# A change to a kernel

A Trainium2 kernel in raw Bass. Each change is traced through the code before it is run; then its result is given, and at the end why.

## The kernel

This version passes the check below. Parts that the changes do not touch are left out, as marked.

~~~python
import concourse.bass as bass
from concourse import mybir
from contextlib import ExitStack
F32 = mybir.dt.float32
BF16 = mybir.dt.bfloat16
I32 = mybir.dt.int32
ALU = mybir.AluOpType
ACT = mybir.ActivationFunctionType
P = 128
def sweep(eng, count, unroll, stages, reach=2):
    def static_step(s):
        for lag, stage in stages:
            if 0 <= s - lag < count:
                stage(s - lag, (s - lag) % unroll, (s - lag) // unroll)
    turns = (count - 1) // unroll
    first = -(-(max(lag for lag, _ in stages) + reach) // unroll)
    for s in range(first * unroll):
        static_step(s)
    with eng.Fori(first, turns) as i:
        for u in range(unroll):
            for lag, stage in stages:
                stage(i * unroll + (u - lag), (u - lag) % unroll, i if u >= lag else i - 1)
    for s in range(turns * unroll, count + max(lag for lag, _ in stages)):
        static_step(s)
def apart(eng):
    eng.nop(nofuse=True)
def later(item, n):
    return not isinstance(item, int) or item >= n
def gnn_kernel(nc, x_in, src_in, dst_in, ea_in, rule_in, w0_in, bias_in, beta_in, w1_in, a_in, out):
    N, D = x_in.shape
    E = src_in.shape[0]
    PH = rule_in.shape[0]
    DB = D // PH
    HD = a_in.shape[0] // 2
    H = D // HD
    GB = 4
    GE = GB * P
    RING = 8
    NG = -(-E // (GE * RING)) * RING
    NB = NG * GB
    CT = -(-NB // P)
    FULL = E // P
    NT = -(-N // P)
    LAST = N - (NT - 1) * P
    NBAT = -(-NT // GB)
    assert NT % GB == 1 and (NT // GB) % 2 == 0 and NG % RING == 0
    TW = D + 2 * H
    BIG = 2.0 ** 126
    NOWHERE = -100000
    EPS = 1e-5
# ... lines 51 to 56 stand in the diff
        def sb(name, shape, dt=F32):
            return ctx.enter_context(nc.sbuf_tensor(name, shape, dt))
        def sem(name):
            return ctx.enter_context(nc.semaphore(name))
        def sems(name, n):
            return [sem(f"{name}{i}") for i in range(n)]
        h_dram = nc.dram_tensor("h_dram", [N, D], F32, kind="Internal").ap()
        wx_dram = nc.dram_tensor("wx_dram", [N + WIN, TW], F32, kind="Internal").ap()
        flag_dram = nc.dram_tensor("flag_dram", [NB * P + P], BF16, kind="Internal").ap()
        blk_dram = nc.dram_tensor("blk_dram", [2, CT * P], I32, kind="Internal").ap()
        ident = sb("ident", [P, P])
        iota_i = sb("iota_i", [P, P], I32)
        iota_f = sb("iota_f", [P, P])
# ... lines 70 to 75 stand in the diff
        beta = sb("beta", [P, 1])
        bias_row = sb("bias_row", [1, D])
# ... lines 78 to 82 left out
        w1_aug = sb("w1_aug", [P, TW])
# ... lines 84 to 89 left out
        packed = sb("packed", [1, CT * P // GB], I32)
        part = sb("part", [1, CT * P // GB], I32)
# ... lines 92 to 115 stand in the diff
        flags = sb("flags", [P, 2, HALF * GE + 1], BF16)
        window = sb("window", [P, RING, GB, H])
        score = sb("score", [P, 2, GE])
        run_max = sb("run_max", [P, 2, GE])
        seg_max = sb("seg_max", [P, 2, GE])
        diff = sb("diff", [P, 2, GE])
        drop = sb("drop", [P, RING])
        scale = sb("scale", [P, RING])
# ... lines 124 to 127 left out
        onehotT = sb("onehotT", [P, 2, GE])
# ... lines 129 to 142 stand in the diff
        base_found = sem("base_found")
        key_rows = sem("key_rows")
        src_rows = sem("src_rows")
        table_T = sem("table_T")
        table_out = sem("table_out")
# ... lines 148 to 152 left out
        a_made = sem("a_made")
# ... lines 154 to 176 stand in the diff
        fin_out = sem("fin_out")
        out_stored = sems("out_stored", 2)
        def layer_sems(k):
            return dict(
                listed=sems(f"listed{k}_", 2),
                flagged=sems(f"flagged{k}_", 2),
                loaded=sems(f"loaded{k}_", RING),
# ... lines 184 to 199 left out
                merged=sem(f"merged{k}"),
                factored=sem(f"factored{k}"),
# ... lines 202 to 214 stand in the diff
        def offsets(eng, g):
            word = eng.value_load(packed[0:1, bass.ds(g, 1)], min_val=0, max_val=(WIN - P) * (1 + OFF + OFF * OFF))
# ... lines 217 to 219 left out
        @block.sync
# ... lines 221 to 233 stand in the diff
            for flat, tile in ((dst_in, dst_i), (src_in, src_i)):
# ... lines 235 to 239 left out
            sp.dma_start(prev_i[0:1, 0, 1:P], dst_in[0:P - 1].rearrange("(a e) -> a e", a=1)).then_inc(edges_in, 16)
            sp.dma_start(prev_i[1:P, 0, :], rows(dst_in, P - 1, P - 1)).then_inc(edges_in, 16)
            sp.dma_start(prev_i[:, 1:ct, :], dst_in[P * P - 1:ct * P * P - 1].rearrange("(t c e) -> c t e", c=P, e=P)
                         ).then_inc(edges_in, 16)
# ... lines 244 to 249 stand in the diff
            for i in range(PH):
# ... lines 251 to 255 left out
            for h in range(H):
                with nc.allow_non_contiguous_dma(reason="a vector of 32 numbers onto partitions"):
# ... lines 258 to 264 stand in the diff
                    sp.dma_start(h_dram[bass.ds(b * GE, GE), :].rearrange("(t p) d -> p t d", p=P),
                                 hn[:, u, :, :]).then_inc(h_stored[u], 16)
            sweep(sp, NBAT, 2, [(0, store_h)])
            sp.wait_ge(const_ready, 1)
# ... lines 269 to 314 left out
            sp.wait_ge(table_out, 2 * CT)
# ... lines 316 to 319 left out
            sweep_edges(sp, [(0, load0), (1, flags0)])
# ... lines 321 to 333 stand in the diff
                    load_lists(g, s, use, L1)
                if later(g, RING):
# ... lines 336 to 338 left out
                for b in range(GB):
                    sp.dma_start(window[:, s, b, :], wx_dram[bass.ds(first + offset[b], P), D + H:TW]).then_inc(L1["windowed"][s], 16)
# ... lines 341 to 360 left out
        def _(pool):
            pool.memset(dst_i[:, CT - 1, :], NOWHERE).then_inc(pads_in, 1)
            pool.memset(prev_i[:, :, :], NOWHERE).then_inc(pads_in, 1)
            pool.memset(src_i[:, CT - 1, :], 0).then_inc(pads_in, 1)
            pool.memset(ident[:, :], 0.0).then_inc(self_pool, 1)
# ... lines 366 to 413 stand in the diff
                base = sum(loads0(q) for q in range(s, min(g, NG) if isinstance(g, int) else 0, RING))
                want = 16 * (base + loads0(g)) if isinstance(g, int) else 16 * (use + 1)
# ... lines 416 to 418 left out
                for b in range(GB):
                    pool.indirect_dma_start(msg[:, s, b, 0:D], None, h_dram,
# ... lines 421 to 429 stand in the diff
                    pool.wait_ge(L1["multiplied"], g - (RING - 1))
                apart(pool)
                for b in range(GB):
                    pool.indirect_dma_start(msg[:, s, b, :], None, wx_dram,
# ... lines 434 to 466 stand in the diff
                if isinstance(g, int) and g == 0:
                    if read_out is not None:
                        act.wait_ge(read_out, 2 * NBAT)
                    act.activation(acc[:, :, 0:WIN], sums[:, par, :, :], ACT.Copy).then_inc(k["merged"], 1)
# ... lines 471 to 475 left out
                act.activation(carried[:, :], acc[:, :, bass.ds(node, 1)].rearrange("p k a -> p (k a)"), ACT.Copy,
                               scale=scale[:, s:s + 1]).then_inc(k["acts"], 1)
                act.wait_ge(k["acts"], g)
                apart(act)
                act.activation(acc[:, 0, bass.ds(node, 1)], sums[:, par, 0, 0:1], ACT.Identity,
                               bias=carried[:, 0:1])
                act.activation(acc[:, 1, bass.ds(node, 1)], sums[:, par, 1, 0:1], ACT.Identity,
                               bias=carried[:, 1:2])
                act.activation(acc[:, :, bass.ds(node + 1, WIN - 1)], sums[:, par, :, 1:WIN], ACT.Copy
# ... lines 485 to 491 stand in the diff
                    act.wait_ge(L0["shifted"], g - 1)
                act.activation(score[:, s % 2, :], bank[s % 2][:, :], ACT.Copy, scale=beta[:, 0:1]
                               ).then_inc(L0["scored"], 1)
            def weigh0(g, s, use):
# ... lines 496 to 501 left out
                act.activation(scale[:, s:s + 1], drop[:, s:s + 1], ACT.Exp).then_inc(L0["factored"], 1)
            def merge0(g, s, use):
                merge(g, s, use, L0, None)
# ... lines 505 to 535 stand in the diff
                    act.wait_ge(L1["summed"], g - (WGT - 1))
                act.activation(wgt[:, s % WGT, :, :].rearrange("p b (h d) -> p (b h) d", h=H),
                               logit_d[:, s % 2, :].rearrange("p (k a) -> p k a", a=1).to_broadcast([P, GB * H, HD]),
                               ACT.Exp).then_inc(L1["weighed"], 1)
                act.activation(scale[:, s:s + 1], bank[3][:, 64 + s:65 + s], ACT.Exp).then_inc(L1["factored"], 1)
            def spread1(g, s, use):
# ... lines 542 to 544 left out
                act.activation(onehotT[:, s % 2, :], bank[0][:, :], ACT.Copy).then_inc(L1["spread"], 1)
            def merge1(g, s, use):
# ... lines 547 to 588 stand in the diff
            dve.wait_ge(base_found, 1)
            link(dve.tensor_tensor(start_f[:, :, 0], dst_f[:, :, 0], bank[0][:, 0:CT], ALU.subtract))
# ... lines 591 to 595 left out
            link(dve.tensor_tensor(start_f[:, :, :], dst_i[:, :, :], prev_i[:, :, :], ALU.not_equal))
# ... lines 597 to 611 stand in the diff
            link(dve.tensor_tensor(packed[:, :], packed[:, :], off_b[:, :, 2], ALU.bitwise_or))
            link(dve.tensor_scalar(part[:, :], packed[:, :], 9, None, ALU.logical_shift_left))
# ... lines 614 to 622 left out
            for j in range(2):
                ins = dve.tensor_scalar(a_heads[:, j * H:(j + 1) * H], head_mask[:, :], a_col[:, j:j + 1], None, ALU.mult)
# ... lines 625 to 676 left out
            def one_hot0(g, s, use):
# ... lines 678 to 696 stand in the diff
                rows = LAST if last else P
                dve.wait_ge(mid_out, b + 1)
# ... lines 699 to 709 stand in the diff
                dve.wait_ge(L1["gathered"][s], 64 * (use + 1))
# ... lines 711 to 713 left out
                dve.tensor_tensor(logit_v[:, :].rearrange("p (b h) -> p b h", h=H),
                                  bank[2][:, 0:GB * H].rearrange("p (b h) -> p b h", h=H),
                                  msg[:, s, :, D:D + H], ALU.add).then_inc(L1["logits"], 1)
# ... lines 717 to 722 left out
            def shift1(g, s, use):
                dve.wait_ge(L1["unturned"], g + 1)
                if later(g, 2):
                    dve.wait_ge(L1["weighed"], g - 1)
                dve.tensor_tensor(logit_d[:, s % 2, :], logit[:, s % WGT, :], bank[3][:, 0:GB * H], ALU.subtract
                                  ).then_inc(L1["shifted"], 1)
# ... lines 729 to 746 stand in the diff
                if later(b, 2):
# ... lines 748 to 754 stand in the diff
            pe.wait_ge(setup_dve, 1)
            pe.matmul(bank[0][:, 0:CT], group_pick[:, :], dst_f[:, :, 0], start=True, stop=True).then_inc(base_found, 1)
            pe.wait_ge(src_rows, 1)
            pe.wait_ge(key_rows, 1)
            for t in range(CT):
                if t:
                    pe.wait_ge(table_out, 2 * t - 1)
# ... lines 762 to 805 left out
            def layer_out(b, u, use):
                last = isinstance(b, int) and b == NBAT - 1
# ... lines 808 to 810 left out
                elif b == 0:
                    pe.wait_ge(L0["merged"], NG)
                for t in range(1 if last else GB):
                    rows = LAST if last else P
                    where = sums[0:rows, u, 0, t * D:(t + 1) * D]
                    pe.matmul(where, aggT[:, u, t * P:t * P + rows], phm[:, :, :].rearrange("p j b -> p (j b)"),
                              start=True, stop=False, skip_group_check=True)
# ... lines 818 to 844 stand in the diff
                    pe.wait_ge(L1["spread"], g)
                for b in range(GB):
                    ins = pe.transpose(bank[0][:, b * P:(b + 1) * P], onehot[:, s, b, :], ident[:, :])
                ins.then_inc(L1["onehotsT"], 1)
            def targets1(g, s, use):
# ... lines 850 to 853 left out
                for b in range(GB):
                    ins = pe.matmul(bank[2][:, b * H:(b + 1) * H], onehotT[:, s % 2, b * P:(b + 1) * P], window[:, s, b, :],
# ... lines 856 to 864 left out
            def unturn1(g, s, use):
# ... lines 866 to 871 left out
                for b in range(GB):
                    ins = pe.transpose(bank[3][:, b * H:(b + 1) * H], seg_max[0:H, s % 2, b * P:(b + 1) * P], ident[0:H, 0:H])
                ins.then_inc(L1["unturned"], 1)
            def sums1(g, s, use):
                segment_sums(g, s, use, L1, None)
# ... lines 877 to 888 stand in the diff
# ... lines 889 to 906 left out
~~~

## The check

Each version is built for the chip and then run in the instruction-level simulator with its race detector on. The run must end, and the outputs must be finite and agree with the reference within bounds. A version can fail by a data race, a semaphore race, a deadlock, NaN or inf, wrong values, a read of memory that it has not written, or a refusal by the build. The simulator fills memory that was never written with NaN and refuses most reads of bytes that still belong to an earlier tile. The race detector takes semaphore waits and drains, with what follows from them, as order. Queue order serves between TensorE's matmuls and transposes, except in the row-tile case below; on another engine it does not order a compute instruction's write after an earlier compute instruction's read, whatever the distance. It also counts as data races, when nothing orders them, two engines on one PSUM bank and 32-partition quadrant, reads included; two matmuls from different row tiles of one tiling mode into one bank and quadrant; and two Pool instructions in which different Q7 cores both read or both write the same 16 partitions, the cores being counted from each operand's start partition. A wait on an engine's compute instruction covers its earlier compute instructions. Most reads of SBUF or PSUM bytes last written under another tensor's name are refused, padding included.

## Change 1, to the kernel above

~~~diff
--- before.py
+++ after.py
@@ -51,6 +51,7 @@
     WIN = GE
     HALF = RING // 2
     OFF = 512
+    WXB = 4
     WGT = 4
     ctx = ExitStack()
     with ctx:
@@ -70,6 +71,7 @@
         group_pick = sb("group_pick", [P, P])
         head_mask = sb("head_mask", [P, H])
         head_spread = sb("head_spread", [H, D])
+        head_pick = sb("head_pick", [P, H])
         ones_row = sb("ones_row", [1, P])
         junk = sb("junk", [1, 1])
         zero_row = sb("zero_row", [1, WIN], BF16)
@@ -92,24 +94,23 @@
         meta = sb("meta", [P, CT * P // GB, 2 * GB], I32)
         nodes = sb("nodes", [P, NT, D])
         hn = sb("hn", [P, 2, GB, D])
+        hn_row = hn[:, :, :, :].rearrange("p u t d -> p u (t d)")
         hT = sb("hT", [P, 2, GE])
-        stats = sb("stats", [P, 2, GB, 6])
-        mv = sb("mv", [P, 2, GB, 2])
-        rstd = sb("rstd", [P, 2, GB])
-        shift = sb("shift", [P, 2, GB])
-        log_var = sb("log_var", [P, 2, GB])
-        eps = sb("eps", [P, 1])
+        stats = sb("stats", [P, NT, 6])
+        mv = sb("mv", [P, NT, 2])
+        spread_v = sb("spread_v", [P, NT])
+        newton = sb("newton", [P, NT])
+        norm = sb("norm", [P, 2, NT])
+        norm_b = sb("norm_b", [P, 2, 2, GB])
         inv = sb("inv", [P, GE])
+        inv_head = sb("inv_head", [P, GB * H])
         aggT = sb("aggT", [P, 2, GE])
-        wx = sb("wx", [P, 2, GB, TW])
         pos = sb("pos", [P, 2, GE])
         elu_e = sb("elu_e", [P, 2, GE])
         fin = sb("fin", [P, 2, GE])
         def over(buffer):
             flat = buffer[:, :, :] if len(buffer.shape) == 3 else buffer[:, :, :, :].rearrange("p a b c -> p a (b c)")
             return flat.rearrange("p a b -> p (a b)")[:, 0:CT * P].rearrange("p (t e) -> p t e", e=P)
-        dst_i, prev_i, src_i = (over(b).bitcast(I32) for b in (pos, elu_e, fin))
-        dst_f, src_f, start_f = (over(b) for b in (aggT, hT, wx))
         acc = sb("acc", [P, 2, N + WIN])
         msg = sb("msg", [P, RING, GB, TW])
         meta_g = sb("meta_g", [P, RING, 2 * GB], I32)
@@ -129,14 +130,17 @@
         logit_v = sb("logit_v", [P, GB * H])
         logit = sb("logit", [P, WGT, GB * H])
         logit_d = sb("logit_d", [P, 2, GB * H])
+        dst_i, prev_i, src_i = (over(b).bitcast(I32) for b in (pos, elu_e, fin))
+        dst_f, src_f, start_f = (over(b) for b in (aggT, hT, seg_max))
         sums = ctx.enter_context(nc.psum_tensor("sums", [P, 2, 2, WIN], F32))
         bank = [ctx.enter_context(nc.psum_tensor(f"bank{i}", [P, GE], F32)) for i in range(4)]
+        LDX = 5
         const_ready = sem("const_ready")
         self_pool = sem("self_pool")
         pads_in = sem("pads_in")
         edges_in = sem("edges_in")
         weights_in = sem("weights_in")
-        x_loaded = sem("x_loaded")
+        x_loaded = sems("x_loaded", LDX)
         node_pad = sem("node_pad")
         setup_dve = sem("setup_dve")
         picks_asked = sem("picks_asked")
@@ -154,23 +158,28 @@
         aug_psum = sem("aug_psum")
         aug_ready = sem("aug_ready")
         phm_ready = sem("phm_ready")
-        ln0_stats = sem("ln0_stats")
-        ln0_h = sem("ln0_h")
+        measured = sem("measured")
+        normed = sem("normed")
+        ln0_numbers = sem("ln0_numbers")
+        ln0_h = sems("ln0_h", 2)
+        ln0_part = sem("ln0_part")
         ln0_sum = sem("ln0_sum")
         h_stored = sems("h_stored", 2)
-        self_ln = sem("self_ln")
         mid_agg = sem("mid_agg")
         mid_out = sem("mid_out")
-        mid_stats = sem("mid_stats")
+        mid_numbers = sem("mid_numbers")
         mid_h = sem("mid_h")
         mid_hT_psum = sem("mid_hT_psum")
         mid_hT = sem("mid_hT")
         mid_wx_psum = sem("mid_wx_psum")
         mid_wx = sem("mid_wx")
-        wx_stored = sems("wx_stored", 2)
+        wx_stored = sems("wx_stored", WXB)
         pads_stored = sem("pads_stored")
-        fin_agg = sem("fin_agg")
+        fin_num = sem("fin_num")
+        fin_den = sem("fin_den")
         fin_psum = sem("fin_psum")
+        fin_inv = sem("fin_inv")
+        fin_y = sem("fin_y")
         fin_neg = sem("fin_neg")
         fin_exp = sem("fin_exp")
         fin_pos = sem("fin_pos")
@@ -202,13 +211,10 @@
                 acts=sem(f"acts{k}"),
             )
         L0, L1 = layer_sems(0), layer_sems(1)
-        LDX = 5
         NE_DMA = 9
         W_DMA = 3 + 2 * PH + H
         self_res = sem("self_res")
         packed_ready = sem("packed_ready")
-        ln0_numbers, mid_numbers, steps0, steps1, ln0_rstd, mid_rstd, eps_set = (
-            sem(n) for n in ("ln0_numbers", "mid_numbers", "steps0", "steps1", "ln0_rstd", "mid_rstd", "eps_set"))
         def sweep_edges(eng, stages):
             sweep(eng, NG, RING, stages, reach=RING)
         block = ctx.enter_context(nc.Block())
@@ -221,13 +227,6 @@
         def _(sp):
             def rows(flat, lo, n):
                 return flat[lo:lo + n * P].rearrange("(c e) -> c e", e=P)
-            step = (NT - 1) // (LDX - 1)
-            for k in range(LDX - 1):
-                sp.dma_start(nodes[:, k * step:(k + 1) * step, :],
-                             x_in[k * step * P:(k + 1) * step * P, :].rearrange("(t p) d -> p t d", p=P)
-                             ).then_inc(x_loaded, 16)
-            sp.wait_ge(node_pad, 1)
-            sp.dma_start(nodes[0:LAST, NT - 1, :], x_in[(NT - 1) * P:N, :]).then_inc(x_loaded, 16)
             sp.wait_ge(pads_in, 3)
             ct = CT - 1
             tail = FULL - ct * P
@@ -244,6 +243,13 @@
             sp.dma_start(prev_i[0:tail, ct, :], rows(dst_in, ct * P * P - 1, tail)).then_inc(edges_in, 16)
             sp.dma_start(prev_i[tail:tail + 1, ct, 0:E - FULL * P + 1],
                          dst_in[FULL * P - 1:E].rearrange("(a e) -> a e", a=1)).then_inc(edges_in, 16)
+            step = (NT - 1) // (LDX - 1)
+            for k in range(LDX - 1):
+                sp.dma_start(nodes[:, k * step:(k + 1) * step, :],
+                             x_in[k * step * P:(k + 1) * step * P, :].rearrange("(t p) d -> p t d", p=P)
+                             ).then_inc(x_loaded[k], 16)
+            sp.wait_ge(node_pad, 1)
+            sp.dma_start(nodes[0:LAST, NT - 1, :], x_in[(NT - 1) * P:N, :]).then_inc(x_loaded[LDX - 1], 16)
             sp.dma_start(w1[:, :], w1_in).then_inc(weights_in, 16)
             sp.dma_start(bias_row[:, :], bias_in.rearrange("(a d) -> a d", a=1)).then_inc(weights_in, 16)
             sp.dma_start(beta[:, :], beta_in.rearrange("(a d) -> a d", a=1).to_broadcast([P, 1])).then_inc(weights_in, 16)
@@ -258,7 +264,7 @@
                     sp.dma_start(a_col[h * HD:(h + 1) * HD, :], a_in.rearrange("(k d) -> d k", k=2)
                                  ).then_inc(weights_in, 16)
             def store_h(b, u, use):
-                sp.wait_ge(ln0_h, b + 1)
+                sp.wait_ge(ln0_h[u], use + 1)
                 if isinstance(b, int) and b == NBAT - 1:
                     sp.dma_start(h_dram[b * GE:N, :], hn[0:LAST, u, 0, :]).then_inc(h_stored[u], 16)
                 else:
@@ -321,13 +327,13 @@
             def store_wx(b, u, use):
                 sp.wait_ge(mid_wx, 2 * b + 2)
                 if isinstance(b, int) and b == NBAT - 1:
-                    sp.dma_start(wx_dram[b * GE:N, :], wx[0:LAST, u, 0, :]).then_inc(wx_stored[u], 16)
+                    sp.dma_start(wx_dram[b * GE:N, :], msg[0:LAST, u, 0, :]).then_inc(wx_stored[u], 16)
                 else:
                     sp.dma_start(wx_dram[bass.ds(b * GE, GE), :].rearrange("(t p) d -> p t d", p=P),
-                                 wx[:, u, :, :]).then_inc(wx_stored[u], 16)
-            sweep(sp, NBAT, 2, [(0, store_wx)])
-            for u in range(2):
-                sp.wait_ge(wx_stored[u], 16 * ((NBAT + 1 - u) // 2))
+                                 msg[:, u, :, :]).then_inc(wx_stored[u], 16)
+            sweep(sp, NBAT, WXB, [(0, store_wx)])
+            for u in range(WXB):
+                sp.wait_ge(wx_stored[u], 16 * ((NBAT - 1 - u) // WXB + 1))
             sp.wait_ge(packed_ready, 1)
             def load1(g, s, use):
                 if s % HALF == 0:
@@ -366,48 +372,51 @@
             pool.memset(group_pick[:, :], 0.0).then_inc(self_pool, 1)
             pool.memset(head_mask[:, :], 1.0).then_inc(self_pool, 1)
             pool.memset(head_spread[:, :], 1.0).then_inc(self_pool, 1)
-            pool.wait_ge(self_pool, 4)
+            pool.memset(head_pick[:, :], 0.0).then_inc(self_pool, 1)
+            pool.wait_ge(self_pool, 5)
             pool.affine_select(out=ident[:, :], in_=ident[:, :], pattern=[[-1, P]], compare_op=ALU.not_equal,
                                fill=1.0, base=0, channel_multiplier=1).then_inc(self_pool, 1)
             pool.affine_select(out=group_pick[:, :].rearrange("p (g b) -> p g b", b=GB),
                                in_=group_pick[:, :].rearrange("p (g b) -> p g b", b=GB),
                                pattern=[[-GB, P // GB], [0, GB]], compare_op=ALU.not_equal,
                                fill=1.0, base=0, channel_multiplier=1).then_inc(self_pool, 1)
+            pool.affine_select(out=head_pick[:, :], in_=head_pick[:, :], pattern=[[-HD, H]], compare_op=ALU.not_equal,
+                               fill=1.0, base=0, channel_multiplier=1).then_inc(self_pool, 1)
             pool.affine_select(out=head_mask[:, :], in_=head_mask[:, :], pattern=[[-HD, H]], compare_op=ALU.is_ge,
                                fill=0.0, base=0, channel_multiplier=1).then_inc(self_pool, 1)
             pool.affine_select(out=head_spread[:, :], in_=head_spread[:, :], pattern=[[1, D]], compare_op=ALU.is_ge,
                                fill=0.0, base=0, channel_multiplier=-HD).then_inc(self_pool, 1)
-            pool.wait_ge(self_pool, 8)
+            pool.wait_ge(self_pool, 10)
             pool.affine_select(out=head_mask[:, :], in_=head_mask[:, :], pattern=[[HD, H]], compare_op=ALU.is_ge,
                                fill=0.0, base=HD - 1, channel_multiplier=-1).then_inc(self_pool, 1)
             pool.affine_select(out=head_spread[:, :], in_=head_spread[:, :], pattern=[[-1, D]], compare_op=ALU.is_ge,
                                fill=0.0, base=HD - 1, channel_multiplier=HD).then_inc(self_pool, 1)
             pool.iota(iota_i[:, :], pattern=[[1, P]], base=0, channel_multiplier=0).then_inc(self_pool, 1)
-            pool.wait_ge(self_pool, 11)
+            pool.wait_ge(self_pool, 13)
             pool.tensor_copy(iota_f[:, :], iota_i[:, :]).then_inc(self_pool, 1)
             pool.memset(ones_row[:, :], 1.0).then_inc(self_pool, 1)
             pool.memset(zero_row[:, :], 0.0).then_inc(self_pool, 1)
             pool.memset(msg[:, :, :, :], 0.0).then_inc(self_pool, 1)
-            pool.wait_ge(self_pool, 15)
+            pool.wait_ge(self_pool, 17)
             pool.memset(junk[:, :], 0.0).then_inc(const_ready, 1)
-            def norm_shift(b, u, inverted, steps, done):
+            def batch_numbers(b, u, done):
                 n = 1 if isinstance(b, int) and b == NBAT - 1 else GB
-                pool.wait_ge(inverted, 2 * b + 2)
                 apart(pool)
-                pool.tensor_tensor(shift[:, u, 0:n], mv[:, u, 0:n, 0], rstd[:, u, 0:n], ALU.mult).then_inc(steps, 1)
-                pool.wait_ge(steps, b + 1)
-                apart(pool)
-                pool.tensor_scalar(shift[:, u, 0:n], shift[:, u, 0:n], -1.0, None, ALU.mult).then_inc(done, 1)
-            def shift0(b, u, use):
-                norm_shift(b, u, ln0_rstd, steps0, ln0_numbers)
+                pool.tensor_copy(norm_b[:, u, :, 0:n], norm[:, :, bass.ds(b * GB, n)]).then_inc(done, 1)
+            def numbers0(b, u, use):
+                if later(b, 2):
+                    pool.wait_ge(ln0_h[u], use)
+                batch_numbers(b, u, ln0_numbers)
             def residual(b, u, use):
-                pool.wait_ge(ln0_h, b + 1)
-                apart(pool)
-                last = isinstance(b, int) and b == NBAT - 1
-                t = GB if not last else 1
-                tiles = nodes[:, bass.ds(b * GB, t), :] if not last else nodes[:, b * GB:b * GB + 1, :]
-                pool.tensor_tensor(tiles, tiles, hn[:, u, 0:t, :], ALU.add).then_inc(ln0_sum, 1)
-            sweep(pool, NBAT, 2, [(0, shift0), (1, residual)])
+                if u == 0:
+                    pool.wait_ge(ln0_h[0], use + 1)
+                    apart(pool)
+                    last = isinstance(b, int) and b == NBAT - 1
+                    t = GB if not last else 1
+                    tiles = nodes[:, bass.ds(b * GB, t), :] if not last else nodes[:, b * GB:b * GB + 1, :]
+                    pool.tensor_tensor(tiles, tiles, hn[:, u, 0:t, :], ALU.add).then_inc(ln0_sum, 1)
+            pool.wait_ge(normed, 1)
+            sweep(pool, NBAT, 2, [(0, numbers0), (2, residual)])
             for u in range(2):
                 pool.wait_ge(h_stored[u], 16 * ((NBAT + 1 - u) // 2))
             def gather0(g, s, use):
@@ -421,9 +430,12 @@
                                             bass.IndirectOffsetOnAxis(ap=meta_g[:, s, b:b + 1], axis=0),
                                             compute_op=ALU.add).then_inc(L0["gathered"][s], 16)
             sweep_edges(pool, [(0, gather0)])
-            def shift1(b, u, use):
-                norm_shift(b, u, mid_rstd, steps1, mid_numbers)
-            sweep(pool, NBAT, 2, [(0, shift1)])
+            def numbers1(b, u, use):
+                if later(b, 2):
+                    pool.wait_ge(mid_h, b - 1)
+                batch_numbers(b, u, mid_numbers)
+            pool.wait_ge(normed, 2)
+            sweep(pool, NBAT, 2, [(0, numbers1)])
             def gather1(g, s, use):
                 pool.wait_ge(L1["listed"][s // HALF], 16 * (use + 1))
                 if later(g, RING):
@@ -434,33 +446,37 @@
                                             bass.IndirectOffsetOnAxis(ap=meta_g[:, s, b:b + 1], axis=0)
                                             ).then_inc(L1["gathered"][s], 16)
             sweep_edges(pool, [(0, gather1)])
+            def denominators(b, u, use):
+                if later(b, 2):
+                    pool.wait_ge(fin_psum, b - 1)
+                apart(pool)
+                w = LAST if isinstance(b, int) and b == NBAT - 1 else GE
+                pool.tensor_copy(hT[:, u, 0:w], acc[:, 1, bass.ds(b * GE, w)]).then_inc(fin_den, 1)
+            pool.wait_ge(L1["merged"], NG)
+            sweep(pool, NBAT, 2, [(0, denominators)])
         @block.scalar
         def _(act):
-            def inverse_deviation(b, u, measured, used, steps):
-                n = 1 if isinstance(b, int) and b == NBAT - 1 else GB
-                act.wait_ge(measured, b + 1)
-                if later(b, 2):
-                    act.wait_ge(used, b - 1)
-                act.activation(log_var[:, u, 0:n], mv[:, u, 0:n, 1], ACT.Ln, bias=eps[:, 0:1]).then_inc(steps, 1)
-                act.wait_ge(steps, 2 * b + 1)
-                act.activation(rstd[:, u, 0:n], log_var[:, u, 0:n], ACT.Exp, scale=-0.5).then_inc(steps, 1)
-            def dev0(b, u, use):
-                inverse_deviation(b, u, ln0_stats, ln0_h, ln0_rstd)
-            def dev1(b, u, use):
-                inverse_deviation(b, u, mid_stats, mid_h, mid_rstd)
             def h0(b, u, use):
-                act.wait_ge(ln0_numbers, b + 1)
-                if later(b, 2):
-                    act.wait_ge(h_stored[u], 16 * use)
-                    act.wait_ge(ln0_sum, b - 1)
-                apart(act)
-                last = isinstance(b, int) and b == NBAT - 1
-                for t in range(1 if last else GB):
-                    ins = act.activation(hn[:, u, t, :], nodes[:, bass.ds(b * GB + t, 1), :].rearrange("p a d -> p (a d)"),
-                                         ACT.Relu, bias=shift[:, u, t:t + 1], scale=rstd[:, u, t:t + 1])
-                ins.then_inc(ln0_h, 1)
-            act.wait_ge(eps_set, 1)
-            sweep(act, NBAT, 2, [(0, dev0), (1, h0)])
+                if u == 0:
+                    act.wait_ge(ln0_numbers, b + 1)
+                    if later(b, 2):
+                        act.wait_ge(h_stored[0], 16 * use)
+                        act.wait_ge(ln0_sum, use)
+                    apart(act)
+                    for t in range(1 if isinstance(b, int) and b == NBAT - 1 else GB):
+                        ins = act.activation(hn[:, u, t, :], nodes[:, bass.ds(b * GB + t, 1), :].rearrange("p a d -> p (a d)"),
+                                             ACT.Relu, bias=norm_b[:, u, 1, t:t + 1], scale=norm_b[:, u, 0, t:t + 1])
+                    ins.then_inc(ln0_h[0], 1)
+            act.wait_ge(const_ready, 1)
+            meta_t = meta[:, :, :].rearrange("p (t g) k -> p t g k", t=CT)
+            for t in range(CT):
+                act.wait_ge(table_T, 2 * t + 1)
+                act.activation(meta_t[:, t, :, 0:GB], bank[2][:, 0:P].rearrange("p (g b) -> p g b", b=GB), ACT.Copy
+                               ).then_inc(table_out, 1)
+                act.wait_ge(table_T, 2 * t + 2)
+                act.activation(meta_t[:, t, :, GB:2 * GB].bitcast(F32), bank[3][:, 0:P].rearrange("p (g b) -> p g b", b=GB),
+                               ACT.Copy).then_inc(table_out, 1)
+            sweep(act, NBAT, 2, [(0, h0)])
             def merge(g, s, use, k, read_out):
                 par = s % 2
                 act.wait_ge(k["summed"], g + 1)
@@ -485,7 +501,6 @@
                                ).then_inc(k["merged"], 1)
             act.wait_ge(weights_in, 16 * W_DMA)
             act.wait_ge(blk_loaded, 16)
-            act.wait_ge(const_ready, 1)
             def score0(g, s, use):
                 act.wait_ge(L0["msgT"], g + 1)
                 if later(g, 2):
@@ -505,31 +520,14 @@
             sweep_edges(act, [(5, merge0), (0, score0), (2, weigh0)])
             def h1(b, u, use):
                 act.wait_ge(mid_numbers, b + 1)
-                last = isinstance(b, int) and b == NBAT - 1
                 if later(b, 2):
                     act.wait_ge(mid_hT_psum, b - 1)
                 apart(act)
-                for t in range(1 if last else GB):
+                for t in range(1 if isinstance(b, int) and b == NBAT - 1 else GB):
                     ins = act.activation(hn[:, u, t, :], nodes[:, bass.ds(b * GB + t, 1), :].rearrange("p a d -> p (a d)"),
-                                         ACT.Relu, bias=shift[:, u, t:t + 1], scale=rstd[:, u, t:t + 1])
+                                         ACT.Relu, bias=norm_b[:, u, 1, t:t + 1], scale=norm_b[:, u, 0, t:t + 1])
                 ins.then_inc(mid_h, 1)
-            def hT1(b, u, use):
-                act.wait_ge(mid_hT_psum, b + 1)
-                if later(b, 2):
-                    act.wait_ge(mid_wx_psum, b - 1)
-                w = P if isinstance(b, int) and b == NBAT - 1 else GE
-                act.activation(hT[:, u, 0:w], bank[1][:, 0:w], ACT.Copy).then_inc(mid_hT, 1)
-            def wx1(b, u, use):
-                act.wait_ge(mid_wx_psum, b + 1)
-                if later(b, 2):
-                    act.wait_ge(wx_stored[u], 16 * use)
-                last = isinstance(b, int) and b == NBAT - 1
-                t = 1 if last else GB
-                act.activation(wx[:, u, 0:t, 0:D], bank[2][:, 0:t * D].rearrange("p (t d) -> p t d", d=D), ACT.Copy
-                               ).then_inc(mid_wx, 1)
-                act.activation(wx[:, u, 0:t, D:TW], bank[3][:, 0:t * 2 * H].rearrange("p (t d) -> p t d", d=2 * H), ACT.Copy
-                               ).then_inc(mid_wx, 1)
-            sweep(act, NBAT, 2, [(1, dev1), (2, h1), (2, hT1), (2, wx1)])
+            sweep(act, NBAT, 2, [(0, h1)])
             def weigh1(g, s, use):
                 act.wait_ge(L1["shifted"], g + 1)
                 if later(g, WGT):
@@ -547,42 +545,53 @@
                 merge(g, s, use, L1, mid_agg)
             sweep_edges(act, [(5, weigh1), (1, spread1), (8, merge1)])
             def elu(b, u, use):
-                act.wait_ge(fin_psum, b + 1)
+                act.wait_ge(fin_y, b + 1)
                 if later(b, 2):
                     act.wait_ge(fin_out, b - 1)
-                last = isinstance(b, int) and b == NBAT - 1
-                w = D if last else GE
-                act.activation(elu_e[:, u, 0:w], bank[u][:, 0:w], ACT.Relu, scale=-1.0).then_inc(fin_neg, 1)
+                w = D if isinstance(b, int) and b == NBAT - 1 else GE
+                r = LAST if isinstance(b, int) and b == NBAT - 1 else P
+                act.activation(elu_e[0:r, u, 0:w], aggT[0:r, u, 0:w], ACT.Relu, scale=-1.0).then_inc(fin_neg, 1)
                 act.wait_ge(fin_neg, b + 1)
-                act.activation(elu_e[:, u, 0:w], elu_e[:, u, 0:w], ACT.Exp, scale=-1.0).then_inc(fin_exp, 1)
-            sweep(act, NBAT, 2, [(0, elu)])
+                act.activation(elu_e[0:r, u, 0:w], elu_e[0:r, u, 0:w], ACT.Exp, scale=-1.0).then_inc(fin_exp, 1)
+            def numerators(b, u, use):
+                if later(b, 2):
+                    act.wait_ge(fin_psum, b - 1)
+                apart(act)
+                w = LAST if isinstance(b, int) and b == NBAT - 1 else GE
+                act.activation(hn_row[:, u, 0:w], acc[:, 0, bass.ds(b * GE, w)], ACT.Copy).then_inc(fin_num, 1)
+            act.wait_ge(L1["merged"], NG)
+            sweep(act, NBAT, 2, [(1, elu), (0, numerators)])
         @block.vector
         def _(dve):
-            dve.memset(eps[:, :], EPS).then_inc(eps_set, 1)
             dve.memset(nodes[:, NT - 1, :], 0.0).then_inc(node_pad, 1)
             links = [0]
             def link(ins):
                 links[0] += 1
                 ins.then_inc(setup_dve, 1)
                 dve.wait_ge(setup_dve, links[0])
-            def moments(b, u, done, self_base):
-                last = isinstance(b, int) and b == NBAT - 1
-                n = 1 if last else GB
+            def statistics(b):
                 apart(dve)
-                for t in range(n):
-                    ins = dve.bn_stats(stats[:, u, t, :], nodes[:, bass.ds(b * GB + t, 1), :].rearrange("p a d -> p (a d)"))
-                ins.then_inc(self_ln, 1)
-                dve.wait_ge(self_ln, self_base + b + 1)
+                for t in range(1 if isinstance(b, int) and b == NBAT - 1 else GB):
+                    ins = dve.bn_stats(stats[:, bass.ds(b * GB + t, 1), :].rearrange("p a k -> p (a k)"),
+                                       nodes[:, bass.ds(b * GB + t, 1), :].rearrange("p a d -> p (a d)"))
+                ins.then_inc(measured, 1)
+            def moments(b):
                 apart(dve)
-                for t in range(n):
-                    ins = dve.bn_aggr(mv[:, u, t, :], stats[:, u, t, :])
-                ins.then_inc(done, 1)
-            def norm0(b, u, use):
-                if later(b, 2):
-                    dve.wait_ge(ln0_h, b - 1)
-                moments(b, u, ln0_stats, 0)
-            dve.wait_ge(x_loaded, 16 * LDX)
-            sweep(dve, NBAT, 2, [(0, norm0)])
+                for t in range(1 if isinstance(b, int) and b == NBAT - 1 else GB):
+                    ins = dve.bn_aggr(mv[:, bass.ds(b * GB + t, 1), :].rearrange("p a k -> p (a k)"),
+                                      stats[:, bass.ds(b * GB + t, 1), :].rearrange("p a k -> p (a k)"))
+                return ins
+            def norm_numbers():
+                y, t, v = norm[:, 0, :], newton[:, :], spread_v[:, :]
+                link(dve.tensor_scalar(v, mv[:, :, 1], EPS, None, ALU.add))
+                link(dve.tensor_scalar(t.bitcast(I32), v.bitcast(I32), 1, None, ALU.logical_shift_right))
+                link(dve.tensor_scalar(y.bitcast(I32), t.bitcast(I32), -1, 0x5F3759DF, ALU.mult, ALU.add))
+                for step in range(4):
+                    link(dve.tensor_tensor(t, y, y, ALU.mult))
+                    link(dve.tensor_tensor(t, t, v, ALU.mult))
+                    link(dve.tensor_scalar(t, t, -0.5, 1.5, ALU.mult, ALU.add))
+                    link(dve.tensor_tensor(y, y, t, ALU.mult))
+                dve.scalar_tensor_tensor(norm[:, 1, :], mv[:, :, 0], -1.0, y, ALU.mult, ALU.mult).then_inc(normed, 1)
             dve.wait_ge(edges_in, 16 * (NE_DMA + 2))
             link(dve.tensor_copy(dst_f[:, :, :], dst_i[:, :, :]))
             dve.tensor_copy(src_f[:, :, :], src_i[:, :, :]).then_inc(src_rows, 1)
@@ -597,15 +606,36 @@
             dve.tensor_scalar(flag_b[:, :, :], start_f[:, :, :], -BIG, None, ALU.mult).then_inc(flags_made, 1)
             dve.tensor_tensor(dst_f[:, :, :], dst_f[:, :, :], blk_f[:, :, 2:3].to_broadcast([P, CT, P]), ALU.subtract
                               ).then_inc(key_rows, 1)
-            dve.wait_ge(const_ready, 1)
-            meta_t = meta[:, :, :].rearrange("p (t g) k -> p t g k", t=CT)
-            for t in range(CT):
-                dve.wait_ge(table_T, 2 * t + 1)
-                dve.tensor_copy(meta_t[:, t, :, 0:GB], bank[2][:, 0:P].rearrange("p (g b) -> p g b", b=GB)
-                                ).then_inc(table_out, 1)
-                dve.wait_ge(table_T, 2 * t + 2)
-                dve.tensor_copy(meta_t[:, t, :, GB:2 * GB].bitcast(F32), bank[3][:, 0:P].rearrange("p (g b) -> p g b", b=GB)
-                                ).then_inc(table_out, 1)
+            per = (NT - 1) // (LDX - 1) // GB
+            for k in range(LDX - 1):
+                dve.wait_ge(x_loaded[k], 16)
+                with dve.Fori(k * per, (k + 1) * per) as b:
+                    statistics(b)
+            dve.wait_ge(x_loaded[LDX - 1], 16)
+            statistics(NBAT - 1)
+            dve.wait_ge(measured, NBAT)
+            with dve.Fori(0, NBAT - 1) as b:
+                moments(b)
+            link(moments(NBAT - 1))
+            norm_numbers()
+            def h0(b, u, use):
+                if u == 1:
+                    dve.wait_ge(ln0_numbers, b + 1)
+                    if later(b, 2):
+                        dve.wait_ge(h_stored[1], 16 * use)
+                        dve.wait_ge(ln0_part, 3 * use)
+                    apart(dve)
+                    for t in range(GB):
+                        ins = dve.tensor_scalar(run_max[:, 0, t * D:(t + 1) * D],
+                                                nodes[:, bass.ds(b * GB + t, 1), :].rearrange("p a d -> p (a d)"),
+                                                norm_b[:, u, 0, t:t + 1], norm_b[:, u, 1, t:t + 1], ALU.mult, ALU.add)
+                    ins.then_inc(ln0_part, 1)
+                    dve.wait_ge(ln0_part, 3 * use + 1)
+                    lnx = run_max[:, 0, :].rearrange("p (t d) -> p t d", d=D)
+                    dve.tensor_scalar(hn[:, u, :, :], lnx, 0.0, None, ALU.max).then_inc(ln0_h[1], 1)
+                    tiles = nodes[:, bass.ds(b * GB, GB), :]
+                    dve.scalar_tensor_tensor(tiles, lnx, 0.0, tiles, ALU.max, ALU.add).then_inc(ln0_part, 2)
+            sweep(dve, NBAT, 2, [(0, h0)])
             dve.wait_ge(blk_loaded, 16)
             off_b = blk_row[0:1, 0, :].rearrange("a (g b) -> a g b", b=GB)
             link(dve.tensor_scalar(packed[:, :], off_b[:, :, 3], 9, None, ALU.logical_shift_left))
@@ -678,19 +708,17 @@
                 one_hot(g, s, use, L0)
             sweep_edges(dve, [(0, one_hot0), (1, maxima0), (3, products0)])
             dve.wait_ge(L0["merged"], NG)
-            def average(b, u, use, k_sem, used):
+            def average0(b, u, use):
                 last = isinstance(b, int) and b == NBAT - 1
                 w = LAST if last else GE
                 cols = bass.ds(b * GE, w)
                 if later(b, 1):
-                    dve.wait_ge(k_sem, 2 * b)
-                if later(b, 2):
-                    dve.wait_ge(used, b - 1)
-                dve.reciprocal(inv[:, 0:w], acc[:, 1, cols]).then_inc(k_sem, 1)
-                dve.wait_ge(k_sem, 2 * b + 1)
-                dve.tensor_tensor(aggT[:, u, 0:w], acc[:, 0, cols], inv[:, 0:w], ALU.mult).then_inc(k_sem, 1)
-            def average0(b, u, use):
-                average(b, u, use, mid_agg, mid_out)
+                    dve.wait_ge(mid_agg, 2 * b)
+                if later(b, 2):
+                    dve.wait_ge(mid_out, b - 1)
+                dve.reciprocal(inv[:, 0:w], acc[:, 1, cols]).then_inc(mid_agg, 1)
+                dve.wait_ge(mid_agg, 2 * b + 1)
+                dve.tensor_tensor(aggT[:, u, 0:w], acc[:, 0, cols], inv[:, 0:w], ALU.mult).then_inc(mid_agg, 1)
             def finish0(b, u, use):
                 last = isinstance(b, int) and b == NBAT - 1
                 t = 1 if last else GB
@@ -699,11 +727,31 @@
                 tiles = nodes[0:rows, b * GB:b * GB + 1, :] if last else nodes[:, bass.ds(b * GB, GB), :]
                 dve.tensor_tensor(tiles, tiles, sums[0:rows, u, 0, 0:t * D].rearrange("p (t d) -> p t d", d=D), ALU.add
                                   ).then_inc(self_res, 1)
-                if later(b, 2):
-                    dve.wait_ge(mid_h, b - 1)
                 dve.wait_ge(self_res, b + 1)
-                moments(b, u, mid_stats, NBAT)
-            sweep(dve, NBAT, 2, [(1, finish0), (0, average0)])
+                statistics(b)
+            def moments0(b, u, use):
+                dve.wait_ge(measured, NBAT + b + 1)
+                ins = moments(b)
+                if isinstance(b, int) and b == NBAT - 1:
+                    link(ins)
+            sweep(dve, NBAT, 2, [(1, finish0), (2, moments0), (0, average0)])
+            norm_numbers()
+            def hT1(b, u, use):
+                dve.wait_ge(mid_hT_psum, b + 1)
+                if later(b, 2):
+                    dve.wait_ge(mid_wx_psum, b - 1)
+                w = P if isinstance(b, int) and b == NBAT - 1 else GE
+                dve.tensor_copy(hT[:, u % 2, 0:w], bank[u % 2][:, 0:w]).then_inc(mid_hT, 1)
+            def wx1(b, u, use):
+                dve.wait_ge(mid_wx_psum, b + 1)
+                if later(b, WXB):
+                    dve.wait_ge(wx_stored[u], 16 * use)
+                t = 1 if isinstance(b, int) and b == NBAT - 1 else GB
+                dve.tensor_copy(msg[:, u, 0:t, 0:D], bank[2 + u % 2][:, 0:t * D].rearrange("p (t d) -> p t d", d=D)
+                                ).then_inc(mid_wx, 1)
+                dve.tensor_copy(msg[:, u, 0:t, D:TW], sums[:, u % 2, 1, 0:t * 2 * H].rearrange("p (t d) -> p t d", d=2 * H)
+                                ).then_inc(mid_wx, 1)
+            sweep(dve, NBAT, WXB, [(1, hT1), (3, wx1)])
             def one_hot1(g, s, use):
                 one_hot(g, s, use, L1)
             def logits1(g, s, use):
@@ -729,18 +777,32 @@
             def products1(g, s, use):
                 products(g, s, use, L1)
             sweep_edges(dve, [(3, logits1), (5, shift1), (4, maxima1), (0, one_hot1), (6, products1)])
-            dve.wait_ge(L1["merged"], NG)
-            def average1(b, u, use):
-                average(b, u, use, fin_agg, fin_psum)
+            def divide(b, u, use):
+                last = isinstance(b, int) and b == NBAT - 1
+                t = 1 if last else GB
+                w, r = t * D, (LAST if last else P)
+                dve.wait_ge(fin_psum, b + 1)
+                if later(b, 1):
+                    dve.wait_ge(fin_y, b)
+                dve.reciprocal(inv_head[0:r, 0:t * H], bank[2 + u][0:r, 0:t * H]).then_inc(fin_inv, 1)
+                if later(b, 2):
+                    dve.wait_ge(fin_exp, b - 1)
+                    dve.wait_ge(fin_pos, b - 1)
+                dve.wait_ge(fin_inv, b + 1)
+                dve.tensor_tensor(aggT[0:r, u, 0:w].rearrange("p (k d) -> p k d", d=HD),
+                                  bank[u][0:r, 0:w].rearrange("p (k d) -> p k d", d=HD),
+                                  inv_head[0:r, 0:t * H].rearrange("p (k a) -> p k a", a=1).to_broadcast([r, t * H, HD]),
+                                  ALU.mult).then_inc(fin_y, 1)
             def finish1(b, u, use):
                 last = isinstance(b, int) and b == NBAT - 1
                 t = 1 if last else GB
-                w = t * D
-                dve.wait_ge(fin_neg, b + 1)
+                w, r = t * D, (LAST if last else P)
                 tiles = nodes[:, b * GB:b * GB + 1, :] if last else nodes[:, bass.ds(b * GB, GB), :]
-                r = LAST if last else P
+                if later(b, 2):
+                    dve.wait_ge(fin_out, b - 1)
+                dve.wait_ge(fin_y, b + 1)
                 dve.scalar_tensor_tensor(pos[0:r, u, 0:w].rearrange("p (t d) -> p t d", d=D),
-                                         bank[u][0:r, 0:w].rearrange("p (t d) -> p t d", d=D), 0.0, tiles[0:r],
+                                         aggT[0:r, u, 0:w].rearrange("p (t d) -> p t d", d=D), 0.0, tiles[0:r],
                                          ALU.max, ALU.add).then_inc(fin_pos, 1)
                 dve.wait_ge(fin_pos, b + 1)
                 dve.wait_ge(fin_exp, b + 1)
@@ -748,7 +810,7 @@
                     dve.wait_ge(out_stored[u], 16 * use)
                 dve.scalar_tensor_tensor(fin[0:r, u, 0:w], elu_e[0:r, u, 0:w], -1.0, pos[0:r, u, 0:w], ALU.add, ALU.add
                                          ).then_inc(fin_out, 1)
-            sweep(dve, NBAT, 2, [(0, average1), (1, finish1)])
+            sweep(dve, NBAT, 2, [(1, finish1), (0, divide)])
         @block.tensor
         def _(pe):
             pe.wait_ge(const_ready, 1)
@@ -818,27 +880,28 @@
                     ins = pe.matmul(where, ones_row[0:1, 0:rows], bias_row[0:1, :], start=False, stop=True,
                                     skip_group_check=True)
                 ins.then_inc(mid_out, 1)
+            sweep(pe, NBAT, 2, [(0, layer_out)])
+            def turn_h(b, u, use):
+                pe.wait_ge(mid_h, b + 1)
+                if later(b, 2):
+                    pe.wait_ge(mid_hT, b - 1)
+                for t in range(1 if isinstance(b, int) and b == NBAT - 1 else GB):
+                    ins = pe.transpose(bank[u][:, t * P:(t + 1) * P], hn[:, u, t, :], ident[:, :])
+                ins.then_inc(mid_hT_psum, 1)
             def layer_in(b, u, use):
-                last = isinstance(b, int) and b == NBAT - 1
-                n = 1 if last else GB
-                pe.wait_ge(mid_h, b + 1)
-                if later(b, 1):
-                    pe.wait_ge(mid_hT, b)
-                for t in range(n):
-                    ins = pe.transpose(bank[1][:, t * P:(t + 1) * P], hn[:, u, t, :], ident[:, :])
-                ins.then_inc(mid_hT_psum, 1)
                 pe.wait_ge(mid_hT, b + 1)
-                if later(b, 1):
-                    pe.wait_ge(mid_wx, 2 * b)
-                for t in range(n):
-                    pe.matmul(bank[2][:, t * D:(t + 1) * D], hT[:, u, t * P:(t + 1) * P], w1_aug[:, 0:D],
+                if later(b, 2):
+                    pe.wait_ge(mid_wx, 2 * b - 2)
+                elif isinstance(b, int) and b == 0:
+                    pe.wait_ge(self_res, NBAT)
+                for t in range(1 if isinstance(b, int) and b == NBAT - 1 else GB):
+                    pe.matmul(bank[2 + u][:, t * D:(t + 1) * D], hT[:, u, t * P:(t + 1) * P], w1_aug[:, 0:D],
                               start=True, stop=True)
-                    ins = pe.matmul(bank[3][:, t * 2 * H:(t + 1) * 2 * H], hT[:, u, t * P:(t + 1) * P], w1_aug[:, D:TW],
+                    ins = pe.matmul(sums[:, u, 1, t * 2 * H:(t + 1) * 2 * H], hT[:, u, t * P:(t + 1) * P], w1_aug[:, D:TW],
                                     start=True, stop=True)
                 ins.then_inc(mid_wx_psum, 1)
-            sweep(pe, NBAT, 2, [(0, layer_out), (2, layer_in)])
+            sweep(pe, NBAT, 2, [(1, turn_h), (2, layer_in)])
             pe.wait_ge(mid_wx, 2 * NBAT)
-            pe.wait_ge(mid_stats, NBAT)
             def onehotT1(g, s, use):
                 pe.wait_ge(L1["onehots"], g + 1)
                 if later(g, 1):
@@ -877,12 +940,15 @@
             sweep_edges(pe, [(4, turn1), (1, onehotT1), (7, sums1), (2, targets1), (4, unturn1)])
             def turn_out(b, u, use):
                 last = isinstance(b, int) and b == NBAT - 1
-                pe.wait_ge(fin_agg, 2 * b + 2)
-                if later(b, 2):
-                    pe.wait_ge(fin_pos, b - 1)
-                    pe.wait_ge(fin_neg, b - 1)
+                pe.wait_ge(fin_num, b + 1)
+                pe.wait_ge(fin_den, b + 1)
+                if later(b, 2):
+                    pe.wait_ge(fin_y, b - 1)
+                r = LAST if last else P
                 for t in range(1 if last else GB):
-                    ins = pe.transpose(bank[u][0:P, t * D:(t + 1) * D], aggT[:, u, t * P:(t + 1) * P], ident[:, :])
+                    pe.transpose(bank[u][0:r, t * D:(t + 1) * D], hn_row[:, u, t * P:t * P + r], ident[:, :])
+                    ins = pe.matmul(bank[2 + u][0:r, t * H:(t + 1) * H], hT[:, u, t * P:t * P + r], head_pick[:, :],
+                                    start=True, stop=True)
                 ins.then_inc(fin_psum, 1)
             sweep(pe, NBAT, 2, [(0, turn_out)])
 _INS = ["x", "src", "dst", "edge_attr_128", "L0_gnn_phm_rule", "L0_gnn_W", "L0_gnn_bias", "L0_gnn_beta",
~~~

### Trace

1. Hunks in order.
- `WXB = 4`, `head_pick`, `inv_head`, `hn_row`; `stats`, `mv` grow to NT rows; `norm`, `norm_b`, `newton`, `spread_v` replace the per-batch numbers; `wx` goes; `start_f` now lies over `seg_max`.
- Semaphores: `x_loaded`, `ln0_h` and `wx_stored` become lists; new `measured`, `normed`, `ln0_part`, `fin_num`, `fin_den`, `fin_inv`, `fin_y`.
- SP: x loads follow the edge loads; `store_wx` reads `msg[:, u]` in 4 slots.
- Pool: `head_pick` built; `batch_numbers` copies `norm` to `norm_b`; residual for even batches; `denominators` into `hT`.
- ACT: `meta` copies, even `h0`, `h1`, `numerators` into `hn_row`, `elu` from `aggT`.
- DVE: `statistics`, `moments`, `norm_numbers`, odd `h0` through `run_max`, `hT1`, `wx1`, `divide`.
- PE: `turn_h`, `layer_in` into `bank[2 + u]` and `sums[:, u, 1]`, new `turn_out`.

2. Pool constants. Five memsets give 5, five selects give 10, two selects and the iota give 13, four more give 17. All four waits match. `head_pick[p, h]` is 1 where p = h·HD, which picks one denominator row per head.

3. Layer-0 statistics. NT = 4(NBAT−1)+1, so `step` = NBAT−1 tiles and `per` = (NBAT−1)//4 batches. The four loops cover every batch only if NBAT−1 divides by 4; N is not printed, and the assert gives only an even number. Each load has its own semaphore. `dve.wait_ge(measured, NBAT)` orders `stats` before `bn_aggr`, and `link(moments(NBAT - 1))` orders `mv` before `norm_numbers`. The seed 0x5F3759DF goes through the fp32 ALU and loses low bits; four Newton steps remove that error.

4. `norm_b` in layer 0. `numbers0(b)` waits `ln0_h[u] >= use`, the end of h0(b−2) on the same slot. On DVE that increment sits on the max instruction, which follows the `tensor_scalar` reads of `norm_b`. Pool order is numbers(2), residual(0), numbers(3). ACT h0(2) needs `ln0_numbers >= 3` and `ln0_sum >= 1`, both reachable after h0(0). No cycle forms.

5. Odd `h0` and `ln0_part`. Each use adds 1+2. At b=1 the wait is ≥1; at b=3 it is ≥3 and then ≥4. Only DVE increments it, and the +2 of a use cannot issue before its +1 has been waited for, so the values are unambiguous. The wait ≥3·use also orders the rewrite of `run_max[:, 0]` after both reads of `lnx`. Does the last odd `h0` precede later DVE use of `run_max` and `nodes`? The next DVE code calls `link`, whose wait covers earlier DVE instructions.

6. `meta` copies on ACT. `table_out` again counts 2 per t, and PE and SP wait on the same numbers. ACT waits on `table_T` before its h0 sweep; DVE makes `key_rows` before waiting for `ln0_numbers`, so PE is not held. SP's `store_h` precedes the left-out lines 269 to 314, which are not examined. The int32 output of an ACT Copy has no printed precedent, and the Trainium skill does not say how it converts.

7. `start_f` over `seg_max`. CT·P elements must fit in 2·GE = 1024; CT is not printed. Its last reader, the `flag_b` op, is covered by later DVE links before the edge sweep writes `seg_max`.

8. Middle statistics. The second `norm_numbers` rewrites `norm`, last read by Pool in `numbers0`. Pool's copies are waited by ACT h0 (`ln0_numbers >= b+1`, up to NBAT for the last, even batch), and ACT's `merged` reaches DVE through `dve.wait_ge(L0["merged"], NG)`. `moments0(b)` waits `measured >= NBAT+b+1`, matching `statistics(b)` in `finish0`. `numbers1` waits `normed >= 2` and `mid_h >= b−1`; slot reuse is closed.

9. `sweep` with WXB=4 on DVE, lags 1 and 3, reach 2: first = ceil(5/4) = 2, so 8 static steps. In the loop, u=0 lag 3 gives item 4i−3, slot 1, use i−1, and (4i−3)//4 = i−1, consistent. If turns is below 2 the static parts overlap; that depends on NBAT. `wx1(5)` waits `wx_stored[1] >= 16`, the store of batch 1. Final counts: for NBAT=41, slot 0 holds 11 stores = 40//4+1, slot 1 holds 39//4+1 = 10. Correct.

10. Middle-phase ordering. PE step s runs turn_h(s−1), layer_in(s−2). DVE step s runs hT1(s−1), wx1(s−3). layer_in(b) needs hT1(b) and wx1(b−2), both at DVE step b+1; hT1(b) needs turn_h(b) at PE step b+1 and layer_in(b−2) at PE step b. wx1(b−2) needs layer_in(b−2). No cycle. `bank[u]` is guarded by `mid_hT >= b−1`, `bank[2+u]` and `sums[:, u, 1]` by `mid_wx >= 2b−2`. Each `sums[:, u, k]` is 512 fp32, one bank, so `sums[:, u, 1]` is apart from `sums[:, u, 0]`.

11. `msg` reused as staging. Layer-0 readers of `msg` precede `L0["merged"] >= NG`, which DVE waited for. Are `gather1` writes ordered after the stores that read `msg`? `gather1` waits `L1["listed"]`, raised by `load_lists` in `load1`, which SP issues after waiting on all four `wx_stored`. That chain closes it. The last store reads only `msg[0:LAST, u, 0]`.

12. Dropped `pe.wait_ge(mid_stats, NBAT)`. It guarded DVE's reads of `sums` in `finish0`. `mid_wx >= 2·NBAT` now comes from later DVE instructions and covers them, including the reads of `sums[:, u % 2, 1]`.

13. Final phase inputs. `denominators` writes `hT` after `L1["merged"] >= NG`, which follows PE's sums and so PE's `layer_in` reads; it also follows DVE's `hT1` writes through PE. `numerators` rewrites `hn` after the same wait; both guard slots with `fin_psum >= b−1`. ACT order elu(s−1), numerators(s): elu(b) needs divide(b), which needs turn_out(b), which needs numerators(b), issued one step earlier.

14. PSUM in `turn_out`. `bank[u]` and `bank[2+u]` for b≥2 wait `fin_y >= b−1`, covering the reciprocal too. For b=0,1, ACT's `spread1` reads of `bank[0]` are covered by `fin_num`. DVE's layer-1 reads of banks 2 and 3 precede `products1` of the last group, and so the last merge, provided `segment_sums` waits on it; those lines are left out. ACT no longer reads these banks, so no reader pair collides. `divide` takes one PSUM input per instruction.

15. `divide` and `finish1`. `inv_head` is rewritten after `fin_y >= b`; `aggT[:, u]` after `fin_exp` and `fin_pos >= b−1`; `pos` after `fin_out >= b−1`. The last batch reads only rows `0:r` and columns `0:w`, all written. A zero denominator gives inf only where the former reciprocal of `acc[:, 1]` saw the same values.

16. Weighing. No printed line shows a certain fault. The riskiest new access is `gather1` overwriting `msg` slots that `store_wx` reads, closed by SP's `wx_stored` waits ahead of `load1`. What remains open is build-side: register-addressed `bn_stats` outputs, the integer immediate, the ACT int32 copy, and the unprinted size N. The forecast is a pass, with a refusal by the build the next most likely.

Verdict before the run: it passes the check (chance of passing: 57 in 100).

### Result

The version failed with a data race.

~~~text
RaceCondition: Single-core race (core 0)
READ(nodes) without proper synchronization with prior op WRITE(nodes) which is Pool instruction #46, but this READ is only synchronized with Pool instructions through #45.
Prior Instruction I-2726 :  PL TensorTensor out=[dt.float32@nodes_set+6144:[[6272, 128], [1, 128]]] in=[dt.float32@nodes_set+6144:[[6272, 128], [1, 128]], dt.float32@hn_set:[[1024, 128], [1, 128]]] op=AluOpType.add  update:S[ln0_sum]++1
Current Instruction I-8271 : DVE TensorTensor wait:S[mid_out]>=13 out=[dt.float32@nodes_set+6144:[[6272, 106], [1, 128]]] in=[dt.float32@nodes_set+6144:[[6272, 106], [1, 128]], dt.float32@sums_set:[[2048, 106], [1, 128]]] op=AluOpType.add  update:S[self_res]++1
~~~

## Trying a fix

The message sets DVE's read of `nodes` at +6144, tile 48, in `finish0` of the last batch (`mid_out` >= 13, so NBAT is 13) against Pool's `residual(12)`, instruction #46. Pool now sums only the even batches, seven increments of `ln0_sum`. ACT's last wait on it, in `h0(12)`, is for use = 6, that is `residual(10)`; through `merged` DVE learns of nothing later, which fits #45. Nothing counts the seventh. Formerly `finish0(11)` waited on `mid_h`, which came from ACT after `mid_numbers`, hence after later Pool work, and so covered the last residual. The change removed that wait and put `numbers1` behind `normed`. A repair must make DVE wait for all seven sums before `finish0`. One wait before the sweep does this; restoring the `mid_h` wait would deadlock against `normed`.

~~~diff
--- before.py
+++ after.py
@@ -709,4 +709,5 @@
             sweep_edges(dve, [(0, one_hot0), (1, maxima0), (3, products0)])
             dve.wait_ge(L0["merged"], NG)
+            dve.wait_ge(ln0_sum, (NBAT + 1) // 2)
             def average0(b, u, use):
                 last = isinstance(b, int) and b == NBAT - 1
~~~

NBAT is 13, so even batches 0 to 12 give (13 + 1) // 2 = 7 increments, and the wait covers Pool's last residual and its earlier copies. Pool issues that residual before its gathers and needs only ACT's `h0(12)`, so no cycle arises. No memory or semaphore is added. The traced orders of `msg`, `hT`, `hn` and the final banks close on the printed lines; the remaining risk is a hidden fault in the later phases or in left-out waits. Chance of passing: 85 in 100.

The patched version passed the check.

The pass confirms that the missing order was on Pool's last sum, and no second fault showed; it was not run on a chip. The patch cures the fault: DVE now waits for all seven. The wait also stands ahead of `average0` and the earlier `finish0` batches, which do not need it. Of the `finish0` batches only the last reads that tile, so a wait ahead of its `tensor_tensor` would also serve. Not every order named before the run closes on printed lines: that of banks 2 and 3 into the final phase rests on the left-out lines of `segment_sums`, as step 14 says.

## Why change 1 failed

The checker's rule decides: only waits and drains, with what follows from them, order two engines. Before the change PE's interleaved `layer_in` also carried `mid_h` into `mid_out`. Chip harm is unsettled: the whole edge sweep lies between the pair, but the Trainium skill page "GPSIMD Engine Reference" says consecutive Pool instructions are no barrier between Q7 cores.

The trace in hindsight. Step 4 met the semaphore and tested it only for deadlock: "ACT h0(2) needs `ln0_numbers >= 3` and `ln0_sum >= 1`… No cycle forms." It ran no last trip. No step asked who orders Pool's write of `nodes` before `finish0` reads it; step 5 asked that only for DVE's odd batches. The assert makes NBAT odd, so `residual` raises `ln0_sum` (NBAT+1)/2 times while ACT's largest wait is (NBAT−1)/2, one short at any size.

Step 8 visited `finish0` but did not list the removed `dve.wait_ge(mid_h, b - 1)`, and step 10 missed that splitting PE's sweep took `mid_h` out of the path to `mid_out`. Step 16's "No printed line shows a certain fault" is therefore false. Step 9's NBAT=41 was only an example; with 13 the formula gives 4, 3, 3, 3 stores, which is correct. Step 1 has a harmless slip: `wx_stored` was already a list and only grew from 2 to `WXB`. The trace named no second fault, and the run of the patched version showed none.

To carry over. When a change removes a wait or splits an interleaved sweep, list what each removed wait ordered indirectly, not only its named buffer. For an in-place update on one engine that another engine reads later, compare the semaphore's total increments with its largest wait on the last trip.
